# A change to a kernel

A Trainium2 kernel in raw Bass. Each change is traced through the code before it is run; then its result is given, and at the end why.

## The inputs

From the reference program:

~~~python
kernel_name = 'mk_xattn_seq_d1_seqx_r4_e9e1e8'
~~~

The reference program's inputs, by name, type and shape:

~~~text
x: float32 [4, 1024, 256]
ctx_1024: float32 [4, 77, 256]
L0_xattn_Wq: float32 [256, 256]
L0_xattn_Wkv: float32 [512, 256]
L0_xattn_Wo: float32 [256, 256]
L0_xattn_bo: float32 [256]
L0_xattn_ln_q_g: float32 [256]
L0_xattn_ln_q_b: float32 [256]
L0_xattn_ln_kv_g: float32 [256]
L0_xattn_ln_kv_b: float32 [256]
L0_xattn_W1: float32 [1024, 256]
L0_xattn_b1: float32 [1024]
L0_xattn_W2: float32 [256, 1024]
L0_xattn_b2: float32 [256]
~~~

## The kernel

This version passes the check below. Parts that the changes do not touch are left out, as marked.

~~~python
from contextlib import ExitStack
import concourse.bass as bass
from concourse import mybir
F32 = mybir.dt.float32
F32R = mybir.dt.float32r
ALU = mybir.AluOpType
ACT = mybir.ActivationFunctionType
AX = mybir.AxisListType
P = 128
B, NQ, NK, D = 4, 1024, 77, 256
H = 16
HD = D // H
DFF = 4 * D
C = 512
QT = C // P
KT = D // P
FT = DFF // P
NC = B * NQ // C
CPB = NQ // C
HPT = P // HD
NP = H // 2
QPT = P // 32
PTR = 4
HALF = P // 2
SCALE = HD ** -0.5
EPS = 1e-5
GQ, BQ, GKV, BKV, B1 = 0, KT, 2 * KT, 3 * KT, 4 * KT
NPAR = 4 * KT + FT
def step(c, d):
    i, u = c
    u += d
    return i + u // 2, u % 2
def first(c):
    return isinstance(c[0], int) and c == (0, 0)
def upto(c, n, k=0):
    i, u = c
    return i * (2 * n) + (n * u + k)
def build(nc, x, ctx_in, wqT, wkvT, woT, w1T, w2T, params, bo_d, b2_d, out):
# ... lines 39 to 41 left out
    with es:
        def sb(name, shape, dt=F32):
            return es.enter_context(nc.sbuf_tensor(name, shape, dt))
        def sem(name):
            return es.enter_context(nc.semaphore(name))
        wq = [sb(f"wq_{s}", [P, KT, D], F32R) for s in ("hi", "lo")]
        wo = [sb(f"wo_{s}", [P, KT, D], F32R) for s in ("hi", "lo")]
        w1 = [sb(f"w1_{s}", [P, KT, DFF], F32R) for s in ("hi", "lo")]
        w2 = [sb(f"w2_{s}", [P, FT, D], F32R) for s in ("hi", "lo")]
# ... lines 51 to 61 left out
        k_rows = sb("k_rows", [P, NP, B * NK])
        k_stack = sb("k_stack", [P, NP, NK], F32R)
        v_all = sb("v_all", [NK, B, D])
        v_ones = sb("v_ones", [NK, H, 2, HD])
        xs = [sb(f"x_{u}", [P, QT, D]) for u in range(2)]
        stats = sb("stats", [P, QT, 6])
        mv = sb("mv", [P, QT, 2])
# ... lines 69 to 73 left out
        xt = [sb(f"xt_{s}", [P, KT, C], F32R) for s in ("hi", "lo")]
        qt = [sb(f"qt_{s}", [P, KT, C], F32R) for s in ("hi", "lo")]
        q_stack = sb("q_stack", [P, NP, C], F32R)
        neg_max = sb("neg_max", [P, QT, H], F32R)
        neg_max_t = sb("neg_max_t", [H, C], F32R)
        probs = sb("probs", [P, PTR, 2, C])
        o_raw = sb("o_raw", [P, QT, C])
        rsum = sb("rsum", [P, QT, H])
        o_nat = xn
        x2 = [sb(f"x2_{u}", [P, QT, D]) for u in range(2)]
        x2t = [sb(f"x2t_{s}", [P, KT, C], F32R) for s in ("hi", "lo")]
        h_full = sb("h_full", [P, FT, C])
        h = [sb(f"h_{s}", [P, FT, C], F32R) for s in ("hi", "lo")]
        q_stack_v = q_stack[:, :, :].rearrange("p (t g) n -> p t g n", t=KT)
        head_mask_v = head_mask[:].rearrange("p (e g) -> p e g", e=2)
        k_rows_v = k_rows[:, :, :].rearrange("p (t g) n -> p t g n", t=KT)
        w1_raw = h_full[:, 0:4, :].rearrange("p f n -> p (f n)").rearrange("p (k n) -> p k n", k=KT)
        w2_raw = h_full[:, 4:8, :].rearrange("p f n -> p (f n)").rearrange("p (f n) -> p f n", f=FT)
        pv_flat = probs[:, :, :, :].rearrange("p a b n -> p (a b n)")
        wkv_raw = pv_flat[:, 0:1024].rearrange("p (k n) -> p k n", k=KT)
# ... lines 94 to 98 left out
        ps = es.enter_context(nc.psum_tensor("ps", [P, 8, 512], F32))
        PAIR = [ps[:, 0:2, :], ps[:, 2:4, :]]
        BANK = {"A": ps[:, 4, :], "B": ps[:, 5, :], "C": ps[:, 6, :], "D": ps[:, 7, :]}
        AB, CD = "AB", "CD"
        CD_BANKS = [BANK["C"], BANK["D"]]
        TURNED = [PAIR[0][:, 0, :], PAIR[1][:, 0, :]]
        PROJ = [PAIR[0][:, 1, :], PAIR[1][:, 1, :]]
        names = """ctx_loaded wkv_loaded wq_loaded wo_loaded w1_loaded w2_loaded par_loaded rows_loaded
# ... lines 107 to 113 left out
            s_ps max_ready mt_ps mt_ready st_ps exp_ready pv_ps o_raw_ready
            ot_ps rsum_ready o_nat_ready at_ps o_hi_ready o_lo_ready op_ps x2_ready
            x2t_ps x2_hi_ready x2_lo_ready x2b_ready h_ps h_full_ready h_hi_ready h_lo_ready
            y_ps y_ready""".split()
        S = {n: sem(n) for n in names}
        x_loaded = [sem(f"x_loaded_{u}") for u in range(2)]
        out_stored = [sem(f"out_stored_{u}") for u in range(2)]
        block = es.enter_context(nc.Block())
        FIRST = (0, 0)
        Q_DMAS = 3 * QPT + 1
        SPLITS = ((0, 0), (0, 1), (1, 0))
        def f32(ap):
            return ap.bitcast(F32)
        def stacked(r):
            return slice(r, P, 4)
        def stack_keys(eng, r, source, loaded):
# ... lines 130 to 132 left out
        SECOND = (0, 1)
        def second(c):
            return c is not None and isinstance(c[0], int) and c == SECOND
        def maxima_at(front, place):
            if front is None:
                return ()
            if second(front):
                return {"start": (0,), "half divided": (1,), "divided": (2,), "turned": (3,)}.get(place, ())
            return {"turned": (0,), "projected": (1,), "residual": (2,), "end": (3,)}.get(place, ())
        def phases(eng, part1, part2):
            def phase(c, p=None):
                core = c if p is None or p < NC else None
                down = step(c, -2) if p is None or p >= 2 else None
                nxt = step(c, 1) if p is None or p + 1 < NC else None
                up = step(c, -1) if p is None or 1 <= p <= NC else None
                part1(core, down, nxt)
                part2(core, nxt, up, c[1] == 1)
            for p in (0, 1):
                phase((0, p), p)
            with eng.Fori(1, 3) as i:
                for u in range(2):
                    phase((i, u))
            for p in range(6, NC + 2):
                phase((p // 2, p % 2), p)
        @block.sync
        def _(sp):
            sp.dma_start(xs[0][:], x_d[0]).then_inc(x_loaded[0], 16)
            sp.dma_start(wq_raw, wqT).then_inc(S["wq_loaded"], 16)
            sp.wait_ge(x_loaded[0], 16)
            sp.dma_start(xs[1][:], x_d[1]).then_inc(x_loaded[1], 16)
            sp.dma_start(w1_raw, w1T).then_inc(S["w1_loaded"], 16)
            sp.dma_start(w2_raw, w2T).then_inc(S["w2_loaded"], 16)
            def part1(core, down, nxt):
                if down is not None:
                    i, u = down
                    if isinstance(i, int) and i * 2 + u == NC - 1:
                        for s in range(2):
                            q = slice(2 * s, 2 * s + 2)
                            sp.wait_ge(S["y_ready"], upto(down, 2, s + 1))
                            sp.dma_start(out_d[i * 2 + u][:, q, :], x2[u][:, q, :]).then_inc(out_stored[u], 16)
                    else:
                        sp.wait_ge(S["y_ready"], upto(down, 2, 2))
                        sp.dma_start(out_d[i * 2 + u], x2[u][:]).then_inc(out_stored[u], 16)
            def part2(tail, front, up, new_batch):
                if front is None:
                    return
                if tail is not None:
                    sp.wait_ge(S["st_ps"], upto(tail, NP, NP))
                if first(front):
                    sp.wait_ge(S["pick_spread"], 1)
                    sp.wait_ge(S["kd_hi_ready"], KT)
                    stack_keys(sp, 0, 0, "k_first_loaded")
                    sp.wait_ge(S["q_zeroed"], 1)
                for r, s, ready in ((0, 0, "q_hi_ready"), (2, 0, "q_hi_ready"), (1, 1, "q_lo_ready")):
                    sp.wait_ge(S[ready], upto(front, KT, KT))
                    for g in range(QPT):
                        sp.dma_start(f32(q_stack_v[stacked(r), :, g, :]), f32(qt[s][32 * g:32 * g + 32, :, :])
                                     ).then_inc(S["q_stack_loaded"], 16)
                i, u = step(front, 1)
                if tail is not None and not (isinstance(i, int) and i * 2 + u >= NC):
                    sp.wait_ge(S["x2_ready"], upto(tail, 2, 2))
                    sp.dma_start(xs[u][:], x_d[i * 2 + u]).then_inc(x_loaded[u], 16)
                sp.wait_ge(S["mt_ready"], upto(front, 1, 1))
                sp.dma_start(f32(q_stack[3:P:8, :, :]), f32(neg_max_t[:]).unsqueeze(1).broadcast_to([H, NP, C])
                             ).then_inc(S["q_stack_loaded"], 16)
            part2(None, FIRST, None, True)
            phases(sp, part1, part2)
            sp.wait_ge(out_stored[0], 16 * (NC // 2))
            sp.wait_ge(out_stored[1], 16 * (NC // 2) + 16)
        @block.gpsimd
        def _(pool):
# ... lines 204 to 269 left out
            def part1(core, down, nxt):
                if nxt is not None and not (isinstance(nxt[0], int) and nxt[0] == 0):
                    norm(nxt)
                    add_bo(nxt)
                if nxt is not None and nxt[1] == 0:
                    pool.wait_ge(S["s_ps"], upto(core, QT * KT, QT * KT))
                    spread_keys(nxt[0])
                    pool.wait_ge(S["st_ps"], upto(core, NP, NP))
                    choose_keys(nxt[0])
            def part2(tail, front, up, new_batch):
                if tail is not None:
                    _, u = tail
                    pool.wait_ge(S["x2t_ps"], upto(tail, KT, KT))
                    pool.tensor_tensor(x2[u][:], x2[u][:], b2_row[:].unsqueeze(1).broadcast_to([P, QT, D]),
                                       ALU.add).then_inc(S["x2b_ready"], 1)
            phases(pool, part1, part2)
        @block.scalar
        def _(act):
# ... lines 288 to 292 left out
            act.dma_start(bo_row[:], bo_d).then_inc(S["rows_loaded"], 16)
            act.dma_start(b2_row[:], b2_d).then_inc(S["rows_loaded"], 16)
            def place_values(b):
                act.activation(v_ones[:, :, 0, :],
                               v_all[:, bass.ds(b, 1), :].rearrange("k o (h d) -> k (o h) d", d=HD), ACT.Copy
                               ).then_inc(S["v_ones_ready"], 1)
            def turned_hi(c, banks):
                for k in range(KT):
                    act.wait_ge(S["xt_ps"], upto(c, KT, k + 1))
                    act.activation(xt[0][:, k, :], banks[k], ACT.Copy).then_inc(S["xt_hi_ready"], 1)
            def queries_hi(c, banks):
                for t in range(KT):
# ... lines 305 to 339 left out
            def part1(core, down, nxt):
                if core is None:
                    return
                if first(core):
                    act.wait_ge(S["wq_lo_ready"], KT)
                    act.wait_ge(S["wo_lo_ready"], 1)
                for g in range(NP):
                    act.wait_ge(S["st_ps"], upto(core, NP, g + 1))
                    if g >= PTR:
                        act.wait_ge(S["pv_ps"], upto(core, QT, (g - PTR) // 2 + 1))
                    act.activation(probs[0:NK, g % PTR, :, :], PAIR[g % 2][0:NK], ACT.Exp, scale=SCALE
                                   ).then_inc(S["exp_ready"], 1)
                    if second(nxt) and g == 1:
                        queries_hi(nxt, CD_BANKS)
            def part2(tail, front, up, new_batch):
                def silu(*fs):
                    if up is None:
                        return
                    for f in fs:
                        if f == 0:
                            if first(up):
                                act.wait_ge(S["w1_lo_ready"], 1)
                                act.wait_ge(S["w2_lo_ready"], 1)
                            else:
                                act.wait_ge(S["h_lo_ready"], upto(step(up, -1), FT // 2, FT // 2))
                        act.wait_ge(S["h_ps"], upto(up, FT, f + 1))
                        act.activation(h_full[:, f, :], BANK[CD[f % 2]], ACT.Silu,
                                       bias=par[:, B1 + f:B1 + f + 1]).then_inc(S["h_full_ready"], 1)
                if front is not None and not second(front):
                    turned_hi(front, TURNED)
                silu(0, 1)
                if front is not None and not second(front):
                    queries_hi(front, PROJ)
                silu(2)
                if front is not None and new_batch:
                    act.wait_ge(S["pv_ps"], upto(tail, QT, QT))
                    place_values(front[0])
                if tail is not None:
                    for k in range(KT):
                        act.wait_ge(S["at_ps"], upto(tail, KT, k + 1))
                        act.activation(xt[0][:, k, :], BANK[AB[k]], ACT.Copy).then_inc(S["o_hi_ready"], 1)
                silu(3, 4, 5, 6, 7)
                if tail is not None:
                    for k in range(KT):
                        act.wait_ge(S["x2t_ps"], upto(tail, KT, k + 1))
                        act.activation(x2t[0][:, k, :], BANK[AB[k]], ACT.Copy).then_inc(S["x2_hi_ready"], 1)
            phases(act, part1, part2)
        @block.vector
        def _(dve):
# ... lines 389 to 394 left out
            def stats_of(c):
                i, u = c
                dve.wait_ge(x_loaded[u], i * 16 + 16)
                for q in range(QT):
                    dve.bn_stats(stats[:, q, :], xs[u][:, q, :]).then_inc(S["stats_ready"], 1)
                dve.wait_ge(S["stats_ready"], upto(c, QT, QT))
# ... lines 401 to 409 left out
            def turned_lo(c, banks, k):
                dve.wait_ge(S["xt_hi_ready"], upto(c, KT, k + 1))
                dve.tensor_tensor(xt[1][:, k, :], banks[k], f32(xt[0][:, k, :]), ALU.subtract
                                  ).then_inc(S["xt_lo_ready"], 1)
            def queries_lo(c, banks, t):
                dve.wait_ge(S["q_hi_ready"], upto(c, KT, t + 1))
                dve.scalar_tensor_tensor(out=qt[1][:, t, :], in0=banks[t], scalar=q_bias[:, t:t + 1],
                                         in1=f32(qt[0][:, t, :]), op0=ALU.add, op1=ALU.subtract
                                         ).then_inc(S["q_lo_ready"], 1)
            def find_max(c, q):
                for t in range(KT):
                    dve.wait_ge(S["s_ps"], upto(c, QT * KT, KT * q + t + 1))
                    dve.tensor_reduce(neg_max[:, q, :].rearrange("p (a h) -> p a h", a=2)[:, :, QPT * t:QPT * t + QPT],
                                      PAIR[t][:, :, 0:HPT // 2 * NK].rearrange("p a (h k) -> p a h k", k=NK),
                                      AX.X, ALU.max, negate=True).then_inc(S["max_ready"], 1)
            def turned_max(c):
                dve.wait_ge(S["mt_ps"], upto(c, 1, 1))
                dve.tensor_copy(neg_max_t[:], TURNED[0][0:H, :]).then_inc(S["mt_ready"], 1)
            dve.wait_ge(S["ctx_mv"], B)
            stats_of(FIRST)
            mean_var(FIRST)
            dve.wait_ge(S["ctx_rstd"], 1)
            for b in range(B):
                dve.tensor_scalar(ctx[:, b, :], ctx[:, b, :], ctx_mv[:, b, 0:1], ctx_rstd[:, b:b + 1],
                                  ALU.subtract, ALU.mult).then_inc(S["ctx_normed"], 1)
            normalise(FIRST)
            stats_of(SECOND)
# ... lines 437 to 463 left out
            def split_h(c, g):
                if g == 0 and not first(c):
                    dve.wait_ge(S["y_ps"], upto(step(c, -1), 2, 2))
                t = slice(2 * g, 2 * g + 2)
                dve.wait_ge(S["h_full_ready"], upto(c, FT, 2 * g + 2))
                dve.tensor_copy(h[0][:, t, :], h_full[:, t, :]).then_inc(S["h_hi_ready"], 1)
                dve.wait_ge(S["h_hi_ready"], upto(c, FT // 2, g + 1))
                dve.tensor_tensor(h[1][:, t, :], h_full[:, t, :], f32(h[0][:, t, :]), ALU.subtract
                                  ).then_inc(S["h_lo_ready"], 1)
            def save_o(c, *js):
                if c is not None:
                    for j in js:
                        dve.wait_ge(S["pv_ps"], upto(c, QT, j + 1))
                        dve.tensor_copy(o_raw[:, j, :], BANK[AB[j % 2]]).then_inc(S["o_raw_ready"], 1)
            def part1(core, down, nxt):
                if nxt is not None and not second(nxt):
                    stats_of(nxt)
                if down is not None:
                    split_h(down, 3)
                if nxt is not None and not second(nxt):
                    mean_var(nxt)
                if second(nxt):
                    for t in range(KT):
                        queries_lo(nxt, CD_BANKS, t)
                save_o(core, 0)
                if nxt is not None and not second(nxt):
                    normalise(nxt)
                save_o(core, 1)
                if down is not None:
                    _, u = down
                    dve.wait_ge(S["x2b_ready"], upto(down, 1, 1))
                    for s in range(2):
                        dve.wait_ge(S["y_ps"], upto(down, 2, s + 1))
                        y = x2[u][:, 2 * s:2 * s + 2, :]
                        dve.tensor_tensor(y, BANK[CD[s]].rearrange("p (q d) -> p q d", q=2), y, ALU.add
                                          ).then_inc(S["y_ready"], 1)
            def part2(tail, front, up, new_batch):
                def maxima(place):
                    for q in maxima_at(front, place):
                        find_max(front, q)
                for k in range(KT):
                    save_o(tail, 2 + k)
                    if front is not None and not second(front):
                        turned_lo(front, TURNED, k)
                maxima("start")
                if tail is not None:
                    for q in range(QT):
                        dve.wait_ge(S["ot_ps"], upto(tail, QT, q + 1))
                        o_v = BANK[AB[q % 2]].rearrange("p (h e d) -> p h e d", h=H, e=2)
                        dve.reciprocal(rsum[:, q, :], o_v[:, :, 1, 0]).then_inc(S["rsum_ready"], 1)
                        dve.wait_ge(S["rsum_ready"], upto(tail, QT, q + 1))
                        dve.tensor_tensor(o_nat[:, q, :].rearrange("p (h d) -> p h d", h=H), o_v[:, :, 0, :],
                                          rsum[:, q, :].unsqueeze(2).broadcast_to([P, H, HD]), ALU.mult
                                          ).then_inc(S["o_nat_ready"], 1)
                        if q == 1:
                            maxima("half divided")
                maxima("divided")
                if up is not None:
                    split_h(up, 0)
                if front is not None and not second(front):
                    for t in range(KT):
                        queries_lo(front, PROJ, t)
                if tail is not None:
                    for k in range(KT):
                        dve.wait_ge(S["o_hi_ready"], upto(tail, KT, k + 1))
                        dve.tensor_tensor(xt[1][:, k, :], BANK[AB[k]], f32(xt[0][:, k, :]), ALU.subtract
                                          ).then_inc(S["o_lo_ready"], 1)
                maxima("turned")
                if up is not None:
                    split_h(up, 1)
                if tail is not None:
                    i, u = tail
                    if not (isinstance(i, int) and i == 0):
                        dve.wait_ge(out_stored[u], i * 16)
                    dve.wait_ge(S["xbo_ready"], upto(tail, 1, 1))
                    for s in range(2):
                        dve.wait_ge(S["op_ps"], upto(tail, 2, s + 1))
                        q = slice(2 * s, 2 * s + 2)
                        dve.tensor_tensor(x2[u][:, q, :], BANK[AB[s]].rearrange("p (q d) -> p q d", q=2),
                                          xs[u][:, q, :], ALU.add).then_inc(S["x2_ready"], 1)
                maxima("projected")
                maxima("residual")
                maxima("end")
                if front is not None:
                    turned_max(front)
                if up is not None:
                    split_h(up, 2)
                if tail is not None:
                    for k in range(KT):
                        dve.wait_ge(S["x2_hi_ready"], upto(tail, KT, k + 1))
                        dve.tensor_tensor(x2t[1][:, k, :], BANK[AB[k]], f32(x2t[0][:, k, :]), ALU.subtract
                                          ).then_inc(S["x2_lo_ready"], 1)
            phases(dve, part1, part2)
        @block.tensor
        def _(pe):
            def turn(dst, src, n=P):
                return pe.transpose(dst, src, f32(ident[0:n, 0:n]))
            def keep_busy(bank, n):
# ... lines 562 to 570 left out
            def turn_x(c, banks, k):
                pe.wait_ge(S["xn_ready"], upto(c, QT, QT))
                for q in range(QT):
                    last = turn(banks[k][:, q * P:(q + 1) * P], xn[:, q, k * P:(k + 1) * P])
                last.then_inc(S["xt_ps"], 1)
            def project_q(c, banks):
                pe.wait_ge(S["xt_lo_ready"], upto(c, KT, KT))
                for t in range(KT):
                    for n, (w, a) in enumerate(SPLITS):
                        for k in range(KT):
                            last = pe.matmul(banks[t], wq[w][:, k, t * P:(t + 1) * P], xt[a][:, k, :],
                                             start=(n == 0 and k == 0), stop=(n == 2 and k == KT - 1))
                    last.then_inc(S["q_ps"], 1)
            def scores(c, q, new_batch):
                for t in range(KT):
                    if q > 0:
                        pe.wait_ge(S["max_ready"], upto(c, QT * KT, KT * (q - 1) + t + 1))
                    else:
                        pe.wait_ge(S["q_lo_ready"], upto(c, KT, t + 1))
                        if new_batch:
                            pe.wait_ge(S["k_diag_ready"], c[0] * KT + t + 1)
                    for a in range(2):
                        last = pe.matmul(PAIR[t][:, a, 0:HPT // 2 * NK], qt[0][:, t, q * P:(q + 1) * P],
                                         k_diag[:, t, HPT // 2 * a:HPT // 2 * (a + 1), :],
                                         start=True, stop=True)
                    last.then_inc(S["s_ps"], 1)
            def turn_max(c):
                pe.wait_ge(S["max_ready"], upto(c, QT * KT, QT * KT))
                for q in range(QT):
                    last = pe.transpose(TURNED[0][0:H, q * P:(q + 1) * P].bitcast(F32R), neg_max[:, q, :],
                                        ident[:])
                last.then_inc(S["mt_ps"], 1)
# ... lines 603 to 655 left out
            def values(core, j):
                if j == 0 and core[1] == 0:
                    pe.wait_ge(S["v_ones_ready"], core[0] + 1)
                if j == 0 and not first(core):
                    pe.wait_ge(S["x2_lo_ready"], upto(step(core, -1), KT, KT))
                if j >= 2:
                    pe.wait_ge(S["o_raw_ready"], upto(core, QT, j - 1))
                pe.wait_ge(S["exp_ready"], upto(core, NP, 2 * j + 2))
                for n in range(4):
                    last = pe.matmul(BANK[AB[j % 2]][32 * n:32 * n + 32, :],
                                     v_ones[:, 4 * j + n, :, :].rearrange("k e d -> k (e d)"),
                                     probs[0:NK, (2 * j + n // 2) % PTR, n % 2, :], start=True, stop=True,
                                     tile_position=(0, 32 * n))
                last.then_inc(S["pv_ps"], 1)
            def part1(core, down, nxt):
                def down_tile(f, halves=(0, 1)):
                    if down is None:
# ... lines 673 to 726 left out
                        keep_busy(BANK["C"], 6)
                    down_tile(4 + j)
            def part2(tail, front, up, new_batch):
                def up_tiles(f):
                    if up is not None and not (first(up) and f < 2):
                        up_tile(up, f)
                def turn_o(*qs):
                    if tail is None:
                        return
                    for q in qs:
                        if q == 0:
                            pe.wait_ge(S["o_raw_ready"], upto(tail, QT, QT))
                        if q >= 2:
                            pe.wait_ge(S["o_nat_ready"], upto(tail, QT, q - 1))
                        for j in range(QT):
                            last = turn(BANK[AB[q % 2]][:, j * P:(j + 1) * P], o_raw[:, j, q * P:(q + 1) * P])
                        last.then_inc(S["ot_ps"], 1)
                def scores_at(place):
                    for q in maxima_at(front, place):
                        scores(front, q, new_batch)
                turned = front is None or second(front)
                if not turned:
                    pe.wait_ge(S["exp_ready"], upto(tail, NP, NP - 1))
                    turn_x(front, TURNED, 0)
                if tail is not None:
                    values(tail, 3)
                if not turned:
                    pe.wait_ge(S["exp_ready"], upto(tail, NP, NP))
                    turn_x(front, TURNED, 1)
                up_tiles(0)
                scores_at("start")
                turn_o(0, 1)
                up_tiles(1)
                scores_at("half divided")
                turn_o(2, 3)
                scores_at("divided")
                if not turned:
                    project_q(front, PROJ)
                up_tiles(2)
                if tail is not None:
                    pe.wait_ge(S["o_nat_ready"], upto(tail, QT, QT))
                    for k in range(KT):
                        for q in range(QT):
                            last = turn(BANK[AB[k]][:, q * P:(q + 1) * P], o_nat[:, q, k * P:(k + 1) * P])
                        last.then_inc(S["at_ps"], 1)
                up_tiles(3)
                scores_at("turned")
                if front is None:
                    up_tiles(4)
                if tail is not None:
                    if first(tail):
                        pe.wait_ge(S["wo_lo_ready"], 1)
                    pe.wait_ge(S["o_lo_ready"], upto(tail, KT, KT))
                    for s in range(2):
                        for q in range(2):
# ... lines 782 to 786 left out
                                                     start=(m == 0), stop=(m == 3 * KT - 1))
                                    m += 1
                        last.then_inc(S["op_ps"], 1)
                if front is not None:
                    up_tiles(4)
                scores_at("projected")
                up_tiles(5)
                scores_at("residual")
                up_tiles(6)
                scores_at("end")
                up_tiles(7)
                if front is not None:
                    turn_max(front)
                if tail is not None:
                    pe.wait_ge(S["x2_ready"], upto(tail, 2, 2))
                    _, u = tail
                    for k in range(KT):
                        for q in range(QT):
                            last = turn(BANK[AB[k]][:, q * P:(q + 1) * P], x2[u][:, q, k * P:(k + 1) * P])
                        last.then_inc(S["x2t_ps"], 1)
            phases(pe, part1, part2)
def kernel(**inputs):
    import numpy as np
    import concourse.bacc as bacc
# ... lines 811 to 814 left out
    def columns(v):
        return v.reshape(-1, P).T
# ... lines 817 to 825 left out
    args = [nc.dram_tensor(k, v.shape, mybir.dt.from_np(v.dtype), kind="ExternalInput").ap()
            for k, v in arrays.items()]
    out = nc.dram_tensor("out", (B, NQ, D), F32, kind="ExternalOutput").ap()
# ... lines 829 to 832 left out
~~~

## The check

Each version is built for the chip and then run in the instruction-level simulator with its race detector on. The run must end, and the outputs must be finite and agree with the reference within bounds. A version can fail by a data race, a semaphore race, a deadlock, NaN or inf, wrong values, a read of memory that it has not written, or a refusal by the build. The simulator fills memory that was never written with NaN and refuses most reads of bytes that still belong to an earlier tile.

## Change 1, to the kernel above

~~~diff
--- before.py
+++ after.py
@@ -31,7 +31,9 @@
     u += d
     return i + u // 2, u % 2
 def first(c):
-    return isinstance(c[0], int) and c == (0, 0)
+    return c is not None and isinstance(c[0], int) and c == (0, 0)
+def beyond_first(c, n, k):
+    return upto(step(c, -1), n, k)
 def upto(c, n, k=0):
     i, u = c
     return i * (2 * n) + (n * u + k)
@@ -44,6 +46,8 @@
             return es.enter_context(nc.sbuf_tensor(name, shape, dt))
         def sem(name):
             return es.enter_context(nc.semaphore(name))
+        def f32(ap):
+            return ap.bitcast(F32)
         wq = [sb(f"wq_{s}", [P, KT, D], F32R) for s in ("hi", "lo")]
         wo = [sb(f"wo_{s}", [P, KT, D], F32R) for s in ("hi", "lo")]
         w1 = [sb(f"w1_{s}", [P, KT, DFF], F32R) for s in ("hi", "lo")]
@@ -62,7 +66,7 @@
         k_rows = sb("k_rows", [P, NP, B * NK])
         k_stack = sb("k_stack", [P, NP, NK], F32R)
         v_all = sb("v_all", [NK, B, D])
-        v_ones = sb("v_ones", [NK, H, 2, HD])
+        v_ones = sb("v_ones", [NK, H, HD, 2])
         xs = [sb(f"x_{u}", [P, QT, D]) for u in range(2)]
         stats = sb("stats", [P, QT, 6])
         mv = sb("mv", [P, QT, 2])
@@ -75,11 +79,15 @@
         qt = [sb(f"qt_{s}", [P, KT, C], F32R) for s in ("hi", "lo")]
         q_stack = sb("q_stack", [P, NP, C], F32R)
         neg_max = sb("neg_max", [P, QT, H], F32R)
-        neg_max_t = sb("neg_max_t", [H, C], F32R)
+        max_inv = sb("max_inv", [2 * H, C], F32R)
+        neg_max_t = max_inv[0:H, :]
         probs = sb("probs", [P, PTR, 2, C])
         o_raw = sb("o_raw", [P, QT, C])
         rsum = sb("rsum", [P, QT, H])
         o_nat = xn
+        sums = sb("sums", [HALF, KT, HALF])
+        inv = sb("inv", [HALF, KT, HALF])
+        inv_rows = f32(max_inv[H:2 * H, :])
         x2 = [sb(f"x2_{u}", [P, QT, D]) for u in range(2)]
         x2t = [sb(f"x2t_{s}", [P, KT, C], F32R) for s in ("hi", "lo")]
         h_full = sb("h_full", [P, FT, C])
@@ -87,6 +95,8 @@
         q_stack_v = q_stack[:, :, :].rearrange("p (t g) n -> p t g n", t=KT)
         head_mask_v = head_mask[:].rearrange("p (e g) -> p e g", e=2)
         k_rows_v = k_rows[:, :, :].rearrange("p (t g) n -> p t g n", t=KT)
+        inv_all = h_full[:, 4:6, :]
+        o_all = h_full[:, 6:8, :]
         w1_raw = h_full[:, 0:4, :].rearrange("p f n -> p (f n)").rearrange("p (k n) -> p k n", k=KT)
         w2_raw = h_full[:, 4:8, :].rearrange("p f n -> p (f n)").rearrange("p (f n) -> p f n", f=FT)
         pv_flat = probs[:, :, :, :].rearrange("p a b n -> p (a b n)")
@@ -114,7 +124,7 @@
             s_ps max_ready mt_ps mt_ready st_ps exp_ready pv_ps o_raw_ready
             ot_ps rsum_ready o_nat_ready at_ps o_hi_ready o_lo_ready op_ps x2_ready
             x2t_ps x2_hi_ready x2_lo_ready x2b_ready h_ps h_full_ready h_hi_ready h_lo_ready
-            y_ps y_ready""".split()
+            y_ps y_ready sums_loaded inv_ready inv_rows_loaded inv_loaded o_loaded o_scaled""".split()
         S = {n: sem(n) for n in names}
         x_loaded = [sem(f"x_loaded_{u}") for u in range(2)]
         out_stored = [sem(f"out_stored_{u}") for u in range(2)]
@@ -122,8 +132,6 @@
         FIRST = (0, 0)
         Q_DMAS = 3 * QPT + 1
         SPLITS = ((0, 0), (0, 1), (1, 0))
-        def f32(ap):
-            return ap.bitcast(F32)
         def stacked(r):
             return slice(r, P, 4)
         def stack_keys(eng, r, source, loaded):
@@ -133,12 +141,6 @@
         SECOND = (0, 1)
         def second(c):
             return c is not None and isinstance(c[0], int) and c == SECOND
-        def maxima_at(front, place):
-            if front is None:
-                return ()
-            if second(front):
-                return {"start": (0,), "half divided": (1,), "divided": (2,), "turned": (3,)}.get(place, ())
-            return {"turned": (0,), "projected": (1,), "residual": (2,), "end": (3,)}.get(place, ())
         def phases(eng, part1, part2):
             def phase(c, p=None):
                 core = c if p is None or p < NC else None
@@ -162,7 +164,25 @@
             sp.dma_start(xs[1][:], x_d[1]).then_inc(x_loaded[1], 16)
             sp.dma_start(w1_raw, w1T).then_inc(S["w1_loaded"], 16)
             sp.dma_start(w2_raw, w2T).then_inc(S["w2_loaded"], 16)
+            def gather_o(c, j):
+                t, part = j // 2, j % 2
+                sp.wait_ge(S["o_raw_ready"], upto(c, QT, j + 1))
+                sp.dma_start(sums[32 * part:32 * part + 32, t, :], o_raw[1:P:32, j, :]
+                             ).then_inc(S["sums_loaded"], 16)
+                sp.dma_start(o_all[HALF * part:HALF * part + HALF, t, :], o_raw[0:P:2, j, :]
+                             ).then_inc(S["o_loaded"], 16)
+            def rows_of_inv(c, t):
+                sp.wait_ge(S["inv_ready"], beyond_first(c, KT, t + 1))
+                sp.dma_start(inv_rows[HPT * t:HPT * t + HPT, :], inv[:, t, :]).then_inc(S["inv_rows_loaded"], 16)
+            def spread_inv(c, t):
+                sp.wait_ge(S["inv_rows_loaded"], beyond_first(c, KT * 16, (t + 1) * 16))
+                sp.dma_start(inv_all[:, t, :], inv_rows[HPT * t:HPT * t + HPT, :].unsqueeze(1).broadcast_to(
+                    [HPT, HD, C])).then_inc(S["inv_loaded"], 16)
             def part1(core, down, nxt):
+                if core is not None and not first(core):
+                    gather_o(core, 0)
+                    gather_o(core, 1)
+                    rows_of_inv(core, 0)
                 if down is not None:
                     i, u = down
                     if isinstance(i, int) and i * 2 + u == NC - 1:
@@ -174,6 +194,12 @@
                         sp.wait_ge(S["y_ready"], upto(down, 2, 2))
                         sp.dma_start(out_d[i * 2 + u], x2[u][:]).then_inc(out_stored[u], 16)
             def part2(tail, front, up, new_batch):
+                if tail is not None and not first(tail):
+                    spread_inv(tail, 0)
+                    gather_o(tail, 2)
+                    gather_o(tail, 3)
+                    rows_of_inv(tail, 1)
+                    spread_inv(tail, 1)
                 if front is None:
                     return
                 if tail is not None:
@@ -193,7 +219,7 @@
                     sp.wait_ge(S["x2_ready"], upto(tail, 2, 2))
                     sp.dma_start(xs[u][:], x_d[i * 2 + u]).then_inc(x_loaded[u], 16)
                 sp.wait_ge(S["mt_ready"], upto(front, 1, 1))
-                sp.dma_start(f32(q_stack[3:P:8, :, :]), f32(neg_max_t[:]).unsqueeze(1).broadcast_to([H, NP, C])
+                sp.dma_start(f32(q_stack[3:P:8, :, :]), f32(neg_max_t).unsqueeze(1).broadcast_to([H, NP, C])
                              ).then_inc(S["q_stack_loaded"], 16)
             part2(None, FIRST, None, True)
             phases(sp, part1, part2)
@@ -277,9 +303,9 @@
                     pool.wait_ge(S["st_ps"], upto(core, NP, NP))
                     choose_keys(nxt[0])
             def part2(tail, front, up, new_batch):
-                if tail is not None:
-                    _, u = tail
-                    pool.wait_ge(S["x2t_ps"], upto(tail, KT, KT))
+                if up is not None:
+                    _, u = up
+                    pool.wait_ge(S["x2t_ps"], upto(up, KT, KT))
                     pool.tensor_tensor(x2[u][:], x2[u][:], b2_row[:].unsqueeze(1).broadcast_to([P, QT, D]),
                                        ALU.add).then_inc(S["x2b_ready"], 1)
             phases(pool, part1, part2)
@@ -293,7 +319,7 @@
             act.dma_start(bo_row[:], bo_d).then_inc(S["rows_loaded"], 16)
             act.dma_start(b2_row[:], b2_d).then_inc(S["rows_loaded"], 16)
             def place_values(b):
-                act.activation(v_ones[:, :, 0, :],
+                act.activation(v_ones[:, :, :, 0],
                                v_all[:, bass.ds(b, 1), :].rearrange("k o (h d) -> k (o h) d", d=HD), ACT.Copy
                                ).then_inc(S["v_ones_ready"], 1)
             def turned_hi(c, banks):
@@ -365,20 +391,31 @@
                         act.wait_ge(S["h_ps"], upto(up, FT, f + 1))
                         act.activation(h_full[:, f, :], BANK[CD[f % 2]], ACT.Silu,
                                        bias=par[:, B1 + f:B1 + f + 1]).then_inc(S["h_full_ready"], 1)
+                def o_hi(k):
+                    act.wait_ge(S["o_scaled"], beyond_first(tail, KT, k + 1))
+                    act.activation(xt[0][:, k, :], o_all[:, k, :], ACT.Copy).then_inc(S["o_hi_ready"], 1)
                 if front is not None and not second(front):
                     turned_hi(front, TURNED)
                 silu(0, 1)
                 if front is not None and not second(front):
                     queries_hi(front, PROJ)
-                silu(2)
                 if front is not None and new_batch:
                     act.wait_ge(S["pv_ps"], upto(tail, QT, QT))
                     place_values(front[0])
-                if tail is not None:
+                if first(tail):
                     for k in range(KT):
                         act.wait_ge(S["at_ps"], upto(tail, KT, k + 1))
                         act.activation(xt[0][:, k, :], BANK[AB[k]], ACT.Copy).then_inc(S["o_hi_ready"], 1)
-                silu(3, 4, 5, 6, 7)
+                    silu(2, 3, 4, 5, 6, 7)
+                elif tail is not None:
+                    o_hi(0)
+                    silu(2, 3)
+                    o_hi(1)
+                    silu(4, 5)
+                    act.wait_ge(S["o_lo_ready"], upto(tail, KT, KT))
+                    silu(6, 7)
+                else:
+                    silu(2, 3, 4, 5, 6, 7)
                 if tail is not None:
                     for k in range(KT):
                         act.wait_ge(S["x2t_ps"], upto(tail, KT, k + 1))
@@ -424,7 +461,7 @@
                                       AX.X, ALU.max, negate=True).then_inc(S["max_ready"], 1)
             def turned_max(c):
                 dve.wait_ge(S["mt_ps"], upto(c, 1, 1))
-                dve.tensor_copy(neg_max_t[:], TURNED[0][0:H, :]).then_inc(S["mt_ready"], 1)
+                dve.tensor_copy(neg_max_t, TURNED[0][0:H, :]).then_inc(S["mt_ready"], 1)
             dve.wait_ge(S["ctx_mv"], B)
             stats_of(FIRST)
             mean_var(FIRST)
@@ -475,7 +512,17 @@
                     for j in js:
                         dve.wait_ge(S["pv_ps"], upto(c, QT, j + 1))
                         dve.tensor_copy(o_raw[:, j, :], BANK[AB[j % 2]]).then_inc(S["o_raw_ready"], 1)
+            def invert_sums(c, t):
+                dve.wait_ge(S["sums_loaded"], beyond_first(c, QT * 16, (2 * t + 2) * 16))
+                dve.reciprocal(inv[:, t, :], sums[:, t, :]).then_inc(S["inv_ready"], 1)
+            def scale_o(c, t):
+                dve.wait_ge(S["o_loaded"], beyond_first(c, QT * 16, (2 * t + 2) * 16))
+                dve.wait_ge(S["inv_loaded"], beyond_first(c, KT * 16, (t + 1) * 16))
+                dve.tensor_tensor(o_all[:, t, :], o_all[:, t, :], inv_all[:, t, :], ALU.mult
+                                  ).then_inc(S["o_scaled"], 1)
             def part1(core, down, nxt):
+                if down is not None:
+                    split_h(down, 2)
                 if nxt is not None and not second(nxt):
                     stats_of(nxt)
                 if down is not None:
@@ -489,6 +536,8 @@
                 if nxt is not None and not second(nxt):
                     normalise(nxt)
                 save_o(core, 1)
+                if core is not None and not first(core):
+                    invert_sums(core, 0)
                 if down is not None:
                     _, u = down
                     dve.wait_ge(S["x2b_ready"], upto(down, 1, 1))
@@ -498,40 +547,7 @@
                         dve.tensor_tensor(y, BANK[CD[s]].rearrange("p (q d) -> p q d", q=2), y, ALU.add
                                           ).then_inc(S["y_ready"], 1)
             def part2(tail, front, up, new_batch):
-                def maxima(place):
-                    for q in maxima_at(front, place):
-                        find_max(front, q)
-                for k in range(KT):
-                    save_o(tail, 2 + k)
-                    if front is not None and not second(front):
-                        turned_lo(front, TURNED, k)
-                maxima("start")
-                if tail is not None:
-                    for q in range(QT):
-                        dve.wait_ge(S["ot_ps"], upto(tail, QT, q + 1))
-                        o_v = BANK[AB[q % 2]].rearrange("p (h e d) -> p h e d", h=H, e=2)
-                        dve.reciprocal(rsum[:, q, :], o_v[:, :, 1, 0]).then_inc(S["rsum_ready"], 1)
-                        dve.wait_ge(S["rsum_ready"], upto(tail, QT, q + 1))
-                        dve.tensor_tensor(o_nat[:, q, :].rearrange("p (h d) -> p h d", h=H), o_v[:, :, 0, :],
-                                          rsum[:, q, :].unsqueeze(2).broadcast_to([P, H, HD]), ALU.mult
-                                          ).then_inc(S["o_nat_ready"], 1)
-                        if q == 1:
-                            maxima("half divided")
-                maxima("divided")
-                if up is not None:
-                    split_h(up, 0)
-                if front is not None and not second(front):
-                    for t in range(KT):
-                        queries_lo(front, PROJ, t)
-                if tail is not None:
-                    for k in range(KT):
-                        dve.wait_ge(S["o_hi_ready"], upto(tail, KT, k + 1))
-                        dve.tensor_tensor(xt[1][:, k, :], BANK[AB[k]], f32(xt[0][:, k, :]), ALU.subtract
-                                          ).then_inc(S["o_lo_ready"], 1)
-                maxima("turned")
-                if up is not None:
-                    split_h(up, 1)
-                if tail is not None:
+                def add_o(tail):
                     i, u = tail
                     if not (isinstance(i, int) and i == 0):
                         dve.wait_ge(out_stored[u], i * 16)
@@ -541,18 +557,68 @@
                         q = slice(2 * s, 2 * s + 2)
                         dve.tensor_tensor(x2[u][:, q, :], BANK[AB[s]].rearrange("p (q d) -> p q d", q=2),
                                           xs[u][:, q, :], ALU.add).then_inc(S["x2_ready"], 1)
-                maxima("projected")
-                maxima("residual")
-                maxima("end")
+                def o_lo(k):
+                    dve.wait_ge(S["o_hi_ready"], upto(tail, KT, k + 1))
+                    dve.tensor_tensor(xt[1][:, k, :], BANK[AB[k]] if first(tail) else o_all[:, k, :],
+                                      f32(xt[0][:, k, :]), ALU.subtract).then_inc(S["o_lo_ready"], 1)
+                def x2_lo(c):
+                    for k in range(KT):
+                        dve.wait_ge(S["x2_hi_ready"], upto(c, KT, k + 1))
+                        dve.tensor_tensor(x2t[1][:, k, :], BANK[AB[k]], f32(x2t[0][:, k, :]), ALU.subtract
+                                          ).then_inc(S["x2_lo_ready"], 1)
+                for k in range(KT):
+                    save_o(tail, 2 + k)
+                    if front is not None and not second(front):
+                        turned_lo(front, TURNED, k)
+                if first(tail):
+                    find_max(front, 0)
+                    for q in range(QT):
+                        dve.wait_ge(S["ot_ps"], upto(tail, QT, q + 1))
+                        o_v = BANK[AB[q % 2]].rearrange("p (h d e) -> p h d e", h=H, e=2)
+                        dve.reciprocal(rsum[:, q, :], o_v[:, :, 0, 1]).then_inc(S["rsum_ready"], 1)
+                        dve.wait_ge(S["rsum_ready"], upto(tail, QT, q + 1))
+                        dve.tensor_tensor(o_nat[:, q, :].rearrange("p (h d) -> p h d", h=H), o_v[:, :, :, 0],
+                                          rsum[:, q, :].unsqueeze(2).broadcast_to([P, H, HD]), ALU.mult
+                                          ).then_inc(S["o_nat_ready"], 1)
+                        if q == 1:
+                            find_max(front, 1)
+                    find_max(front, 2)
+                    o_lo(0)
+                    o_lo(1)
+                    find_max(front, 3)
+                    add_o(tail)
+                    turned_max(front)
+                    x2_lo(tail)
+                    return
+                if tail is not None:
+                    scale_o(tail, 0)
+                    invert_sums(tail, 1)
+                if up is not None:
+                    split_h(up, 0)
                 if front is not None:
+                    for t in range(KT):
+                        queries_lo(front, PROJ, t)
+                if tail is not None:
+                    o_lo(0)
+                if front is not None:
+                    find_max(front, 0)
+                if tail is not None:
+                    scale_o(tail, 1)
+                if front is not None:
+                    find_max(front, 1)
+                if tail is not None:
+                    o_lo(1)
+                if front is not None:
+                    find_max(front, 2)
+                if tail is not None:
+                    add_o(tail)
+                if front is not None:
+                    find_max(front, 3)
                     turned_max(front)
                 if up is not None:
-                    split_h(up, 2)
+                    split_h(up, 1)
                 if tail is not None:
-                    for k in range(KT):
-                        dve.wait_ge(S["x2_hi_ready"], upto(tail, KT, k + 1))
-                        dve.tensor_tensor(x2t[1][:, k, :], BANK[AB[k]], f32(x2t[0][:, k, :]), ALU.subtract
-                                          ).then_inc(S["x2_lo_ready"], 1)
+                    x2_lo(tail)
             phases(dve, part1, part2)
         @block.tensor
         def _(pe):
@@ -663,7 +729,7 @@
                 pe.wait_ge(S["exp_ready"], upto(core, NP, 2 * j + 2))
                 for n in range(4):
                     last = pe.matmul(BANK[AB[j % 2]][32 * n:32 * n + 32, :],
-                                     v_ones[:, 4 * j + n, :, :].rearrange("k e d -> k (e d)"),
+                                     v_ones[:, 4 * j + n, :, :].rearrange("k d e -> k (d e)"),
                                      probs[0:NK, (2 * j + n // 2) % PTR, n % 2, :], start=True, stop=True,
                                      tile_position=(0, 32 * n))
                 last.then_inc(S["pv_ps"], 1)
@@ -727,12 +793,11 @@
                         keep_busy(BANK["C"], 6)
                     down_tile(4 + j)
             def part2(tail, front, up, new_batch):
-                def up_tiles(f):
-                    if up is not None and not (first(up) and f < 2):
-                        up_tile(up, f)
+                def up_tiles(*fs):
+                    for f in fs:
+                        if up is not None and not (first(up) and f < 2):
+                            up_tile(up, f)
                 def turn_o(*qs):
-                    if tail is None:
-                        return
                     for q in qs:
                         if q == 0:
                             pe.wait_ge(S["o_raw_ready"], upto(tail, QT, QT))
@@ -741,39 +806,7 @@
                         for j in range(QT):
                             last = turn(BANK[AB[q % 2]][:, j * P:(j + 1) * P], o_raw[:, j, q * P:(q + 1) * P])
                         last.then_inc(S["ot_ps"], 1)
-                def scores_at(place):
-                    for q in maxima_at(front, place):
-                        scores(front, q, new_batch)
-                turned = front is None or second(front)
-                if not turned:
-                    pe.wait_ge(S["exp_ready"], upto(tail, NP, NP - 1))
-                    turn_x(front, TURNED, 0)
-                if tail is not None:
-                    values(tail, 3)
-                if not turned:
-                    pe.wait_ge(S["exp_ready"], upto(tail, NP, NP))
-                    turn_x(front, TURNED, 1)
-                up_tiles(0)
-                scores_at("start")
-                turn_o(0, 1)
-                up_tiles(1)
-                scores_at("half divided")
-                turn_o(2, 3)
-                scores_at("divided")
-                if not turned:
-                    project_q(front, PROJ)
-                up_tiles(2)
-                if tail is not None:
-                    pe.wait_ge(S["o_nat_ready"], upto(tail, QT, QT))
-                    for k in range(KT):
-                        for q in range(QT):
-                            last = turn(BANK[AB[k]][:, q * P:(q + 1) * P], o_nat[:, q, k * P:(k + 1) * P])
-                        last.then_inc(S["at_ps"], 1)
-                up_tiles(3)
-                scores_at("turned")
-                if front is None:
-                    up_tiles(4)
-                if tail is not None:
+                def project_o():
                     if first(tail):
                         pe.wait_ge(S["wo_lo_ready"], 1)
                     pe.wait_ge(S["o_lo_ready"], upto(tail, KT, KT))
@@ -787,23 +820,59 @@
                                                      start=(m == 0), stop=(m == 3 * KT - 1))
                                     m += 1
                         last.then_inc(S["op_ps"], 1)
-                if front is not None:
-                    up_tiles(4)
-                scores_at("projected")
-                up_tiles(5)
-                scores_at("residual")
-                up_tiles(6)
-                scores_at("end")
-                up_tiles(7)
-                if front is not None:
-                    turn_max(front)
-                if tail is not None:
+                def turn_x2():
                     pe.wait_ge(S["x2_ready"], upto(tail, 2, 2))
                     _, u = tail
                     for k in range(KT):
                         for q in range(QT):
                             last = turn(BANK[AB[k]][:, q * P:(q + 1) * P], x2[u][:, q, k * P:(k + 1) * P])
                         last.then_inc(S["x2t_ps"], 1)
+                if first(tail):
+                    values(tail, 3)
+                    scores(front, 0, new_batch)
+                    turn_o(0, 1)
+                    scores(front, 1, new_batch)
+                    turn_o(2, 3)
+                    scores(front, 2, new_batch)
+                    pe.wait_ge(S["o_nat_ready"], upto(tail, QT, QT))
+                    for k in range(KT):
+                        for q in range(QT):
+                            last = turn(BANK[AB[k]][:, q * P:(q + 1) * P], o_nat[:, q, k * P:(k + 1) * P])
+                        last.then_inc(S["at_ps"], 1)
+                    scores(front, 3, new_batch)
+                    project_o()
+                    turn_max(front)
+                    turn_x2()
+                    return
+                if tail is None:
+                    up_tiles(*range(FT))
+                    return
+                if front is None:
+                    values(tail, 3)
+                    up_tiles(0, 1, 2, 3, 4, 5, 6)
+                    project_o()
+                    up_tiles(7)
+                    turn_x2()
+                    return
+                pe.wait_ge(S["exp_ready"], upto(tail, NP, NP - 1))
+                turn_x(front, TURNED, 0)
+                values(tail, 3)
+                pe.wait_ge(S["exp_ready"], upto(tail, NP, NP))
+                turn_x(front, TURNED, 1)
+                up_tiles(0, 1)
+                project_q(front, PROJ)
+                up_tiles(2, 3)
+                scores(front, 0, new_batch)
+                up_tiles(4)
+                scores(front, 1, new_batch)
+                up_tiles(5)
+                scores(front, 2, new_batch)
+                up_tiles(6)
+                project_o()
+                scores(front, 3, new_batch)
+                up_tiles(7)
+                turn_max(front)
+                turn_x2()
             phases(pe, part1, part2)
 def kernel(**inputs):
     import numpy as np
~~~

### Trace

1. Hunks in order.
   - `first` accepts None; `beyond_first(c, n, k)` counts from the chunk before `c`; `f32` moves up.
   - `v_ones` becomes [NK, H, HD, 2], so a head's values and ones alternate.
   - `neg_max_t` is rows 0..15 of `max_inv`, and `inv_rows` is rows 16..31. New `sums` and `inv`. `inv_all` is `h_full[:, 4:6]`, `o_all` is `h_full[:, 6:8]`.
   - Six new semaphores. `maxima_at` goes.
   - SP gains `gather_o`, `rows_of_inv`, `spread_inv`.
   - Pool adds b2 for `up` instead of `tail`.
   - ACT: `place_values` indexing, `o_hi`, new silu order.
   - DVE: `invert_sums`, `scale_o`, `split_h(down, 2)` moved to part1, part2 reordered.
   - PE: `values` layout, part2 split by case; only the first chunk still turns o.

2. Counts. For (0,1), `step(c,-1)` is (0,0), so `beyond_first(c, 64, 32)` is 32. For (1,0) it is upto((0,1),64,32) = 96. For symbolic (i,0), step gives (i-1,1), hence 128(i-1)+64+32. For the last chunk (3,1) the base is 6*64 = 384. Seven chunks from base 0: the counts agree.

3. Layout. `values` puts head 4j+n on partitions 32n..32n+31, with row 2d+e. `o_raw[1:P:32]` picks d=0, e=1, the sum, for four heads of 512 columns; `sums[32*part:...]` takes [32, 64], 2048 elements each. Head 4*part+n lands on partitions 8*(4*part+n)..+7. `inv[:, t, :]` as [8, 512] restores one row per head, and the broadcast [8,16,512] gives partition 16*head+d. `o_raw[0:P:2]` puts 32n+2d at 64*part+16n+d, the same partition. The values are right. Equal element counts with different shapes are flattened in order; whether the builder objects is not printed.

4. Are the ones still written? `place_values` writes only `[:, :, :, 0]`. The fill of the other half is in a left-out line that the diff does not alter; a fill of the whole buffer would suit both layouts. No verdict from it.

5. `h_full` sharing, middle phase p. Could `gather_o(core, 0)` overwrite slab 6 before `split_h(down, 3)` reads it? DVE issues `split_h(down,2)`, `split_h(down,3)`, then `save_o(core,0)`; SP waits `o_raw_ready`, and the Trainium skill's PSUM page calls the VectorE queue strict FIFO. `spread_inv` to slab 4 follows `inv_ready`, later still. On the other side, ACT writes slabs 4, 5 only after `o_hi(1)` waited for both `o_scaled`, and slabs 6, 7 after `o_lo_ready` at KT. Every slab is guarded.

6. Same slabs at p=1: `down` is None, and slabs 4..7 earlier held `w2_raw`. Silu waits `w2_lo_ready`, but `gather_o((0,1),0)` waits `o_raw_ready` >= 5 only. The engine that splits w2 sits in left-out lines, so that order stays undecided.

7. xt reuse. `o_hi(0)` overwrites `xt[0]` after `queries_hi(front)`, whose body is left out; on DVE, `queries_lo` precedes `o_lo(0)` and requires `q_hi_ready`. PE `project_o` waits `o_lo_ready`. Consistent as printed.

8. Deadlock search, middle phase. PE: `up_tiles(6)` needs bank C drained by silu(4), which follows `o_hi(1)`, `scale_o(tail,1)` and `find_max(front,0)`. `scores(front,0)` was issued before tile 4, so there is no cycle. `project_o` needs `o_lo(1)`, ahead of `find_max(2)` on DVE. SP: `rows_of_inv(tail,1)` needs `invert_sums(tail,1)`, which follows `scale_o(tail,0)`, which needs `spread_inv(tail,0)` and gathers 0, 1, all issued earlier. For p=7, PE tile 6 again needs `o_scaled`, supplied without any PE instruction behind that tile. p=8 has no tail. The moved pool add gives `x2b_ready` for chunk 0 at p=1, and `y_ready` uses it at p=2.

9. Reuse of small buffers. `inv[:, t]` is rewritten next chunk after DVE waited `inv_loaded`, behind `inv_rows_loaded`. `sums` is refilled after SP waited `inv_ready`. `o_raw` is rewritten after DVE waited the full `sums_loaded` and `o_loaded` totals. Ordered throughout.

10. Now the shared DMA semaphores: may increments of different transfers meet a wait?
   - `inv_rows_loaded`: SP waits for each before issuing the next. Clean.
   - `inv_loaded`: spread 1 needs `inv_ready` t=1, after DVE passed the wait for spread 0. Clean.
   - `sums_loaded`: the wait at 32 is passed in `invert_sums(c,0)` before SP can leave `rows_of_inv(c,0)` and issue gathers 2, 3. Clean.
   - `o_loaded`: the first wait is in `scale_o(tail,0)`, at base+32, in part2, behind `save_o(tail,2)` and `save_o(tail,3)`.

11. Follow `o_loaded` for chunk (0,1). SP issues o copies 0 and 1, waits `inv_ready` >= 1, which proves only the two `sums` transfers landed, then waits `inv_rows_loaded` >= 16 and issues `spread_inv`. Next `gather_o(tail,2)` waits `o_raw_ready` >= 7 and issues a third transfer incrementing `o_loaded`, then a fourth. Nothing has waited on `o_loaded` yet. DVE reaches `dve.wait_ge(S["o_loaded"], 32)` after `save_o` 2 and 3, with as many as four transfers in flight worth 64. Does the shared SP queue order them? The Trainium skill's DMA page says completion is not FIFO per issuing engine, and that two in-flight DMAs sharing a semaphore can let a wait pass before the earlier one has landed. So 32 can be made up partly from copy 2 while `o_all[:, 0, :]` is incomplete.

12. Could another edge close it? `inv_loaded` >= 16 comes from a separate transfer. The `sums` copies and `inv_rows` do not prove the o copies complete, nor does `y_ready`, and DVE waits for `out_stored` only in `add_o`, behind `scale_o`. Nothing printed closes it, in any of the seven chunks.

13. Weighing: arithmetic, slabs and wait cycles hold; the w2 and ones lines are unseen. The forecast is a semaphore race on `o_loaded`, whose intermediate wait at base+32 can be met by increments of `gather_o(tail, 2)` or `gather_o(tail, 3)`, first in part2 of chunk (0,1). A data race on `o_all` would be its consequence.

Verdict before the run: it fails with a semaphore race (chance of passing: 24 in 100).

### Result

The version failed with a data race.

~~~text
RaceCondition: Single-core race (core 0)
WRITE(h_full) without proper synchronization with prior op READ(h_full) which is Pool instruction #36, but this WRITE is only synchronized with Pool instructions through #35. The current op is SDMA packets on HWDGE queue of SP (qSPDynamicHW) engines 0,1,2,3,4,5,6,7,8,9,10,11,12,13,14,15 (#37 on engine 0).
Prior Instruction I-453 :  PL TensorTensor wait:S[w2_hi_ready]>=1 out=[dt.float32r@w2_lo_set:[[2048, 128], [1, 2048]]] in=[dt.float32@h_full_set+2048:[[4096, 128], [1, 2048]], dt.float32@w2_hi_set:[[2048, 128], [1, 2048]]] op=AluOpType.subtract  update:S[w2_lo_ready]++1
Current Instruction I-104 :  SP DMACopy out=[dt.float32@h_full_set+3072:[[4096, 64], [1, 512]]] in=[dt.float32@o_raw_set:[[4096, 64], [1, 512]]] queue=qSPDynamicHW mode=Copy oob_is_err=True cce_op=AluOpType.bypass single_packet=False ant_dge_precooked=False  update:S[o_loaded]+=16
~~~

## Trying a fix

Step 6 names this hazard undecided: the copy I-104 of gather_o((0,1), 0) writes h_full from 3072 while Pool #36, I-453, reads w2_raw from 2048. SP lacks w2_lo_ready >= 1, so it must wait there. Step 11's open o_loaded order also needs SP to wait before gather 2.

~~~diff
--- before.py
+++ after.py
@@ -181,4 +181,6 @@
             def part1(core, down, nxt):
                 if core is not None and not first(core):
+                    if second(core):
+                        sp.wait_ge(S["w2_lo_ready"], 1)
                     gather_o(core, 0)
                     gather_o(core, 1)
@@ -197,4 +199,5 @@
                 if tail is not None and not first(tail):
                     spread_inv(tail, 0)
+                    sp.wait_ge(S["o_loaded"], beyond_first(tail, QT * 16, 2 * 16))
                     gather_o(tail, 2)
                     gather_o(tail, 3)
~~~

The first wait orders every SP write into slabs 4 to 7 after Pool's read; Pool's printed phases hold nothing that it needs, so no cycle shows. The second puts copies 2 and 3 after the increments counted at base+32, and those two copies are already issued. The unseen fill of v_ones and the remaining unseen preamble lines are the main risk of another failure. Chance of passing: 76 in 100.

The patched version passed the check.

The run confirms that the patched version passes in the simulator; it was not run on a chip. The `w2_lo_ready` wait cures the reported race. It orders the gathers and spreads after Pool's read, not every SP write into slabs 4 to 7: SP's own load of `w2_raw` stays before that read, as it must. The `o_loaded` wait orders copies 2 and 3 after the increments counted at base+32, as step 11 needed, but gives up their overlap with copies 0 and 1. Neither hunk was run alone, so the need for the second is not proven by a run.

## Why change 1 failed

The Trainium skill's page "Trainium Architecture — The Big Picture" gives the rule: engines run in parallel and synchronize only through semaphores. In the passing kernel the first later writes to these slabs were silu activations, and ACT waits `w2_lo_ready` before `f == 0` of the first chunk. Pool's read itself increments that semaphore. A chip could be harmed too, since a gather landing before that read spoils `w2_lo`. How often that timing occurs is not run.

The trace in hindsight. Step 6 stood at the right place and dropped it: "that order stays undecided". It treated the unseen splitter as the whole question. The printed code showed ACT guarding these slabs in part2 of p=1, and no such wait on SP in part1 of that phase. That made a data race a strong suspicion, which only an indirect order through the left-out lines could have closed. Step 13 then said slabs "hold", which step 6 had not shown, and ranked a part2 fault above this part1 one.

The `o_loaded` argument of steps 11 and 12 stands on the code and the DMA page, but the failing run stopped earlier and no run had the first wait alone, so it is not run.

To carry over. When a change gives scratch memory an earlier writer on another queue, list every earlier reader and writer of those bytes under each alias, setup code included, and check that the new writer is ordered after each of them, by its own wait or through other waits.
